# A change to a kernel

A Trainium2 kernel in Tile for eight cores. Each change is traced through the code before it is run; then its result is given, and at the end why.

## The inputs

From the reference program:

~~~python
kernel_name = 'mk_conv_seq_d2_conv_nchw128_bf2295'
~~~

The reference program's inputs, by name, type and shape, before any split over the cores:

~~~text
x: bfloat16 [4, 128, 64, 64]
L0_conv_Wq: bfloat16 [128, 128]
L0_conv_bq: bfloat16 [128]
L0_conv_Wk: bfloat16 [128, 128]
L0_conv_bk: bfloat16 [128]
L0_conv_Wv: bfloat16 [128, 128]
L0_conv_bv: bfloat16 [128]
L0_conv_Wo: bfloat16 [128, 128]
L0_conv_bo: bfloat16 [128]
L0_conv_gamma: bfloat16 [128]
L0_conv_beta: bfloat16 [128]
L1_conv_conv_spatial_w: bfloat16 [128, 128, 3, 3]
L1_conv_conv_spatial_b: bfloat16 [128]
L1_conv_conv_spectral_w: bfloat16 [256, 256, 1, 1]
L1_conv_conv_spectral_b: bfloat16 [256]
L1_conv_in_proj_w: bfloat16 [512, 128]
L1_conv_conv1d_w: bfloat16 [256, 1, 4]
L1_conv_conv1d_b: bfloat16 [256]
L1_conv_x_proj_w: bfloat16 [40, 256]
L1_conv_dt_proj_w: bfloat16 [256, 8]
L1_conv_dt_proj_b: bfloat16 [256]
L1_conv_A_log: bfloat16 [256, 16]
L1_conv_D: bfloat16 [256]
L1_conv_out_proj_w: bfloat16 [128, 256]
~~~

## The kernel

This version passes the check below.

~~~python
import numpy as np
import ml_dtypes
import concourse.bass as bass
import concourse.tile as tile
from concourse import mybir
F32 = mybir.dt.float32
BF16 = mybir.dt.bfloat16
AF = mybir.ActivationFunctionType
OP = mybir.AluOpType
GROUPS = [list(range(8))]
NTOK = 4096
T = 512
NCH = NTOK // T
HT = T // 2
NH = 4
NKB = NTOK // 128
SCALE = 32 ** -0.5
def input_shard_spec():
    return {"x": (("core_a", "core_b"), None, None, None)}
def _constants():
    hk = np.zeros(64)
    for w in range(1, 64, 2):
        hk[w] = 1.0 / np.tan(np.pi * w / 64) / 32
    i = np.arange(64)
    hm = hk[(i[None, :] - i[:, None]) % 64]
    hr = hk[(i[None, :] + i[:, None]) % 64]
    rr = ((i[None, :] + i[:, None]) % 64 == 0).astype(np.float64)
    z = np.zeros((64, 64))
    same = np.block([[hm, z], [z, hm]])
    mir_h = np.block([[z, hr], [hr, z]])
    mir_r = np.block([[z, rr], [rr, z]])
    ident = np.eye(128)
    ones0 = np.zeros((128, 128))
    ones0[0] = 1.0
    delta = np.zeros((128, 128))
    delta[0, 0] = 1.0
    delta[1, :64] = -hk
    cst = np.stack([ident, same, mir_h, mir_r, ones0, delta], axis=1)
    return cst.astype(ml_dtypes.bfloat16)
def kernel(tc, ins, outs):
    nc = tc.nc
    out = outs[0]
    pid = nc.partition_id()
    half = pid % 2
    pair = pid // 2
    nc.scalar.preload_act_table_set("natural_log_exp_and_others")
    cst_dram = nc.inline_tensor(_constants(), name="csts")
    ones512_dram = nc.inline_tensor(
        np.concatenate([np.ones((1, 512)), np.zeros((127, 512))]).astype(ml_dtypes.bfloat16), name="ones512")
    from contextlib import ExitStack
    with ExitStack() as es:
        cpool = es.enter_context(tc.sbuf_pool(name="consts", bufs=1))
        dpool = es.enter_context(tc.tile_pool(name="dram", bufs=2, space=bass.MemoryType.DRAM))
        wpool = es.enter_context(tc.sbuf_pool(name="work", bufs=2))
        spool_cm = tc.sbuf_pool(name="setup", bufs=1)
        spool = spool_cm.__enter__()
        ps_s = es.enter_context(tc.psum_pool(name="ps_s", bufs=2))
        ps_pv = es.enter_context(tc.psum_pool(name="ps_pv", bufs=1))
        ps_y = es.enter_context(tc.psum_pool(name="ps_y", bufs=1))
        ps_o = es.enter_context(tc.psum_pool(name="ps_o", bufs=2))
        def const(shape, dt, name):
            return cpool.tile(shape, dt, name=name, tag=name)
        def psum(name, dt=F32, n=512):
            return ps_o.tile([128, n], dt, name=name, tag="o")
        x_flat = ins["x"][0].rearrange("c h w -> c (h w)")
        xb = spool.tile([128, NTOK], BF16, name="xb", tag="xb", bufs=1)
        for i in range(4):
            nc.sync.dma_start(out=xb[:, i * 1024:(i + 1) * 1024], in_=x_flat[:, i * 1024:(i + 1) * 1024])
        xq = const([128, NCH, HT], BF16, "xq")
        nc.scalar.dma_start(
            out=xq[:],
            in_=x_flat.rearrange("c (k j t) -> c k j t", k=NCH, j=2)[:, :, bass.ds(half, 1), :].rearrange("c k j t -> c k (j t)"))
        wqkvo = const([128, 4, 128], BF16, "wqkvo")
        for i, nm in enumerate("qkvo"):
            nc.scalar.dma_start(out=wqkvo[:, i, :], in_=ins[f"L0_conv_W{nm}"][:, :])
        csts = const([128, 6, 128], BF16, "cst_sb")
        nc.sync.dma_start(out=csts[:], in_=cst_dram[:])
        ident, m_same, m_mirh, m_mirr, ones0, delta = (csts[:, i, :] for i in range(6))
        ones512 = const([128, 512], BF16, "ones512_sb")
        nc.sync.dma_start(out=ones512[:], in_=ones512_dram[:])
        vecs = const([128, 16], BF16, "vecs")
        vecf = const([128, 16], F32, "vecf")
        nc.gpsimd.memset(vecs[:], 0.0)
        col = lambda ap: ap.rearrange("(p o) -> p o", o=1)
        VQ, VK, VV, VG, VB, VSB, VBR, VBI, VDT, VD, VCO, VCX = range(12)
        for i, nm in ((VQ, "L0_conv_bq"), (VK, "L0_conv_bk"), (VV, "L0_conv_bv"), (VG, "L0_conv_gamma"), (VB, "L0_conv_beta"), (VSB, "L1_conv_conv_spatial_b")):
            nc.sync.dma_start(out=vecs[:, i:i + 1], in_=col(ins[nm][:]))
        dyn = lambda ap, h: ap[bass.ds(h * 128, 128)]
        other = 1 - half
        nc.sync.dma_start(out=vecs[:, VDT:VDT + 1], in_=col(dyn(ins["L1_conv_dt_proj_b"], half)))
        nc.sync.dma_start(out=vecs[:, VD:VD + 1], in_=col(dyn(ins["L1_conv_D"], half)))
        nc.vector.tensor_copy(vecf[:], vecs[:])
        kt = const([128, NTOK], BF16, "kt")
        v = const([128, NKB, NH, 33], BF16, "v")
        qt = spool.tile([128, NCH, HT], BF16, name="qt", tag="qt", bufs=1)
        qm = [const([128, NH, HT], BF16, f"qm{k}") for k in range(NCH)]
        nc.gpsimd.memset(v[:, :, :, 32:33], 1.0)
        for k in range(NCH):
            nc.gpsimd.memset(qm[k][:], 0.0)
        for i in range(8):
            pk = psum("pk")
            nc.tensor.matmul(pk[:], lhsT=wqkvo[:, 1, :], rhs=xb[:, i * 512:(i + 1) * 512], start=True, stop=True)
            nc.vector.tensor_scalar(out=kt[:, i * 512:(i + 1) * 512], in0=pk[:], scalar1=vecf[:, VK:VK + 1], scalar2=None, op0=OP.add)
            if i % 2 == 0:
                c = i // 2
                pq = psum("pq")
                nc.tensor.matmul(pq[:], lhsT=wqkvo[:, 0, :], rhs=xq[:, 2 * c:2 * c + 2, :].rearrange("p k t -> p (k t)"), start=True, stop=True)
                nc.vector.tensor_scalar(out=qt[:, 2 * c:2 * c + 2, :].rearrange("p k t -> p (k t)"), in0=pq[:], scalar1=vecf[:, VQ:VQ + 1], scalar2=None, op0=OP.add)
                for k in (2 * c, 2 * c + 1):
                    for h in range(NH):
                        nc.vector.tensor_copy(qm[k][32 * h:32 * h + 32, h, :], qt[32 * h:32 * h + 32, k, :])
            pv_ = psum("pvp")
            for b in range(4):
                nc.tensor.matmul(pv_[:, b * 128:(b + 1) * 128], lhsT=xb[:, (4 * i + b) * 128:(4 * i + b + 1) * 128], rhs=wqkvo[:, 2, :], start=True, stop=True)
            nc.scalar.copy(out=v[:, 4 * i:4 * i + 4, :, 0:32], in_=pv_[:].rearrange("p (b h d) -> p b h d", b=4, h=NH))
        def tr(dst, srcs):
            pt = ps_o.tile([128, len(srcs), 128], BF16, name="ptr", tag="o")
            for i, s in enumerate(srcs):
                p_in, f_in = s.shape
                nc.tensor.transpose(pt[0:f_in, i, 0:p_in], s, ident[0:p_in, 0:p_in])
            nc.vector.tensor_copy(dst, pt[0:dst.shape[0], :, 0:dst.shape[2]])
        stg = lambda shape, dt, name: spool.tile(shape, dt, name=name, tag=name, bufs=1)
        cw = stg([128, 128 * 9], BF16, "cw")
        nc.sync.dma_start(out=cw[:], in_=ins["L1_conv_conv_spatial_w"].rearrange("o c a b -> o (c a b)"))
        sw = stg([128, 2, 2, 128], BF16, "sw")
        for i in range(2):
            nc.sync.dma_start(out=sw[:, i].rearrange("p a b -> p (a b)"),
                              in_=ins["L1_conv_conv_spectral_w"][i * 128:(i + 1) * 128].rearrange("o c a b -> o (c a b)"))
        ipw = stg([128, 3, 128], BF16, "ipw")
        nc.sync.dma_start(out=ipw[:, 0, :], in_=dyn(ins["L1_conv_in_proj_w"], half))
        nc.sync.dma_start(out=ipw[:, 1, :], in_=dyn(ins["L1_conv_in_proj_w"], other))
        nc.sync.dma_start(out=ipw[:, 2, :], in_=ins["L1_conv_in_proj_w"][bass.ds(half * 128 + 256, 128)])
        c1w = stg([128, 2, 4], BF16, "c1w")
        c1f = stg([128, 2, 4], F32, "c1f")
        cbr = stg([1, 2, 128], BF16, "cbr")
        xpw = stg([40, 2, 128], BF16, "xpw")
        opw = stg([128, 128], BF16, "opw")
        for i, h in enumerate((half, other)):
            nc.sync.dma_start(out=c1w[:, i, :], in_=dyn(ins["L1_conv_conv1d_w"], h).rearrange("d o k -> d (o k)"))
            nc.sync.dma_start(out=cbr[:, i, :], in_=dyn(ins["L1_conv_conv1d_b"], h).rearrange("(o d) -> o d", o=1))
            nc.sync.dma_start(out=xpw[:, i, :], in_=ins["L1_conv_x_proj_w"][:, bass.ds(h * 128, 128)])
        nc.sync.dma_start(out=opw[:], in_=ins["L1_conv_out_proj_w"][:, bass.ds(half * 128, 128)])
        dpw = stg([128, 8], BF16, "dpw")
        nc.sync.dma_start(out=dpw[:], in_=dyn(ins["L1_conv_dt_proj_w"], half))
        alog = stg([128, 16], BF16, "alog")
        nc.sync.dma_start(out=alog[:], in_=dyn(ins["L1_conv_A_log"], half))
        nc.vector.tensor_copy(c1f[:], c1w[:])
        aneg = const([128, 16], F32, "aneg")
        nc.scalar.activation(aneg[:], alog[:], AF.Exp)
        nc.vector.tensor_scalar(out=aneg[:], in0=aneg[:], scalar1=-1.0, scalar2=None, op0=OP.mult)
        comb = stg([128, 4, 128], BF16, "comb")
        w11, w12, w21, w22 = sw[:, 0, 0, :], sw[:, 0, 1, :], sw[:, 1, 0, :], sw[:, 1, 1, :]
        for i, (a, b, op) in enumerate(((w12, w21, OP.subtract), (w12, w21, OP.add), (w11, w22, OP.subtract), (w11, w22, OP.add))):
            nc.vector.tensor_tensor(comb[:, i, :], a, b, op)
        nc.vector.tensor_scalar(out=comb[:, 0, :], in0=comb[:, 0, :], scalar1=0.25, scalar2=None, op0=OP.mult)
        nc.vector.tensor_scalar(out=comb[:, 1, :], in0=comb[:, 1, :], scalar1=-0.25, scalar2=None, op0=OP.mult)
        nc.vector.tensor_scalar(out=comb[:, 2:4, :], in0=comb[:, 2:4, :], scalar1=0.25, scalar2=None, op0=OP.mult)
        cwt = stg([128, 9, 128], BF16, "cwt")
        nc.vector.tensor_scalar(out=cwt[:], in0=cw[:].rearrange("p (c t) -> p t c", t=9), scalar1=0.5, scalar2=None, op0=OP.mult)
        nc.vector.tensor_tensor(cwt[:, 4, :], cwt[:, 4, :], comb[:, 3, :], OP.add)
        convw = const([128, 9, 128], BF16, "convw")
        tr(convw[:, 0:4, :], [cwt[:, i, :] for i in range(4)])
        tr(convw[:, 4:8, :], [cwt[:, i, :] for i in range(4, 8)])
        tr(convw[:, 8:9, :], [cwt[:, 8, :]])
        zw = const([128, 3, 128], BF16, "zw")
        tr(zw[:], [comb[:, i, :] for i in range(3)])
        ipk = stg([128, 2, 4, 128], BF16, "ipk")
        for i in range(2):
            for k in range(4):
                nc.vector.tensor_scalar(out=ipk[:, i, k, :], in0=ipw[:, i, :], scalar1=c1f[:, i, k:k + 1], scalar2=None, op0=OP.mult)
        xcw = const([128, 2, 4, 128], BF16, "xcw")
        for i in range(2):
            tr(xcw[:, i], [ipk[:, i, k, :] for k in range(4)])
        zpw = const([128, 1, 128], BF16, "zpw")
        tr(zpw[:], [ipw[:, 2, :]])
        opt = const([128, 1, 128], BF16, "opt")
        tr(opt[:], [opw[:]])
        xpt = const([128, 2, 128], BF16, "xpt")
        nc.gpsimd.memset(xpt[:], 0.0)
        tr(xpt[:, :, 0:40], [xpw[:, 0, :], xpw[:, 1, :]])
        dpt = const([128, 1, 128], BF16, "dpt")
        nc.gpsimd.memset(dpt[:], 0.0)
        tr(dpt[0:8], [dpw[:]])
        cbrow = const([128, 2, 128], BF16, "cbrow")
        nc.gpsimd.memset(cbrow[:], 0.0)
        nc.vector.tensor_copy(cbrow[0:1], cbr[:])
        diagd = const([128, 128], BF16, "diagd")
        nc.vector.tensor_scalar(out=diagd[:], in0=ident, scalar1=vecf[:, VD:VD + 1], scalar2=None, op0=OP.mult)
        hsb = const([128, 1], F32, "hsb")
        nc.vector.tensor_scalar(out=hsb[:], in0=vecf[:, VSB:VSB + 1], scalar1=0.5, scalar2=None, op0=OP.mult)
        sbrow = const([128, 128], BF16, "sbrow")
        nc.gpsimd.memset(sbrow[:], 0.0)
        for i in range(2):
            nc.sync.dma_start(out=sbrow[i:i + 1, :], in_=ins["L1_conv_conv_spectral_b"][i * 128:(i + 1) * 128].rearrange("(o d) -> o d", o=1))
        nc.vector.tensor_scalar(out=sbrow[0:2, :], in0=sbrow[0:2, :], scalar1=0.5, scalar2=None, op0=OP.mult)
        crow = const([128, 128], BF16, "crow")
        nc.gpsimd.memset(crow[:], 0.0)
        bor = stg([1, 128], BF16, "bor")
        nc.sync.dma_start(out=bor[:], in_=ins["L0_conv_bo"].rearrange("(o d) -> o d", o=1))
        bvm = stg([128, 128], BF16, "bvm")
        nc.gpsimd.memset(bvm[:], 0.0)
        nc.vector.tensor_copy(bvm[:, 0:1], vecs[:, VV:VV + 1])
        pc = psum("pc", n=128)
        nc.tensor.matmul(pc[:], lhsT=bvm[:], rhs=wqkvo[:, 3, :], start=True, stop=True)
        nc.vector.tensor_tensor(crow[0:1, :], pc[0:1, :], bor[:], OP.add)
        x1 = const([128, 3 + NTOK], BF16, "x1")
        nc.gpsimd.memset(x1[:, 0:3], 0.0)
        yg = const([128, NTOK], BF16, "yg")
        zt = const([128, 32, 3, 128], BF16, "zt")
        state = const([128, 16], F32, "state")
        nc.gpsimd.memset(state[:], 0.0)
        eps = const([128, 1], F32, "eps")
        nc.gpsimd.memset(eps[:], 1e-5)
        spool_cm.__exit__(None, None, None)
        mpool = es.enter_context(tc.sbuf_pool(name="mamba", bufs=2, reuse_waits="tile"))
        def attention(k):
            pv = ps_pv.tile([128, 2, NH, 33], F32, name="pv", tag="pv")
            for kb in range(NKB):
                s = ps_s.tile([128, NH, HT], F32, name="s", tag="s")
                for hh in range(2):
                    nc.tensor.matmul(s[:, 2 * hh:2 * hh + 2, :], lhsT=kt[:, kb * 128:(kb + 1) * 128],
                                     rhs=qm[k][:, 2 * hh:2 * hh + 2, :], start=True, stop=True)
                p = wpool.tile([128, NH, HT], BF16, name="p", tag="p", bufs=4)
                nc.scalar.activation(p[:], s[:], AF.Exp, scale=SCALE)
                for qb in range(2):
                    for h in range(NH):
                        nc.tensor.matmul(pv[:, qb, h, :], lhsT=p[:, h, qb * 128:(qb + 1) * 128], rhs=v[:, kb, h, :],
                                         start=(kb == 0 and qb == 0 and h == 0), stop=(kb == NKB - 1), skip_group_check=True)
            rec = wpool.tile([128, 2, NH, 1], F32, name="rec", tag="rec")
            nc.vector.reciprocal(rec[:], pv[:, :, :, 32:33])
            on = wpool.tile([128, 2, NH, 32], BF16, name="on", tag="on")
            nc.vector.tensor_tensor(on[:], pv[:, :, :, 0:32], rec[:].broadcast_to([128, 2, NH, 32]), OP.mult)
            ot = wpool.tile([128, 2, 128], BF16, name="ot", tag="ot")
            tr(ot[:], [on[:, qb].rearrange("p h d -> p (h d)") for qb in range(2)])
            yp = psum("yp", n=256)
            for qb in range(2):
                sl = yp[:, qb * 128:(qb + 1) * 128]
                nc.tensor.matmul(sl, lhsT=ot[:, qb, :], rhs=wqkvo[:, 3, :], start=True, stop=False)
                nc.tensor.matmul(sl, lhsT=xq[:, k, qb * 128:(qb + 1) * 128], rhs=ident, start=False, stop=False)
                nc.tensor.matmul(sl, lhsT=ones0, rhs=crow[:], start=False, stop=True)
            st = wpool.tile([128, 2, 6], F32, name="st", tag="st")
            mv = wpool.tile([128, 2, 2], F32, name="mv", tag="mv")
            rs = wpool.tile([128, 2, 1], F32, name="rs", tag="rs")
            for qb in range(2):
                nc.vector.bn_stats(st[:, qb, :], yp[:, qb * 128:(qb + 1) * 128])
                nc.vector.bn_aggr(mv[:, qb, :], st[:, qb, :])
            nc.scalar.activation(rs[:], mv[:, :, 1:2], AF.Ln, bias=eps[:])
            nc.scalar.activation(rs[:], rs[:], AF.Exp, scale=-0.5)
            xn = wpool.tile([128, 2, 128], BF16, name="xn", tag="xn")
            for qb in range(2):
                nc.vector.tensor_scalar(out=xn[:, qb, :], in0=yp[:, qb * 128:(qb + 1) * 128], scalar1=mv[:, qb, 0:1],
                                        scalar2=rs[:, qb, :], op0=OP.subtract, op1=OP.mult)
            xt = ps_o.tile([128, HT], BF16, name="xt", tag="o")
            for qb in range(2):
                nc.tensor.transpose(xt[:, qb * 128:(qb + 1) * 128], xn[:, qb, :], ident)
            xo = wpool.tile([128, HT], BF16, name="xo", tag="xo")
            nc.vector.tensor_scalar(out=xo[:], in0=xt[:], scalar1=vecf[:, VG:VG + 1], scalar2=vecf[:, VB:VB + 1], op0=OP.mult, op1=OP.add)
            xe = wpool.tile([128, 8, HT], BF16, name="xe", tag="xe")
            with tc.collective(replica_groups=GROUPS, shared_outs=[xe[:]], sems=1, stream="x") as cc:
                (recv,) = cc.sems
                inc = cc.remote_dma_broadcast_einops(xe[:], xo[:], remote_sem=recv, repeat="R p f -> S p R f")
                cc.wait_inc(recv, inc, acquire=[xe[:]])
            nc.gpsimd.tensor_copy(x1[:, 3 + k * T:3 + (k + 1) * T], xe[:].rearrange("p (b j) f -> p b (j f)", j=2)[:, bass.ds(pair, 1), :].squeeze(1))
        def mamba(k):
            base = 3 + k * T
            xm = mpool.tile([128, 3, T], BF16, name="xm", tag="xm", bufs=1)
            for i in range(3):
                px = psum("px")
                if i < 2:
                    for j in range(4):
                        nc.tensor.matmul(px[:], lhsT=xcw[:, i, j, :], rhs=x1[:, base - 3 + j:base - 3 + j + T], start=(j == 0), stop=False)
                    nc.tensor.matmul(px[:], lhsT=cbrow[:, i, :], rhs=ones512[:], start=False, stop=True)
                else:
                    nc.tensor.matmul(px[:], lhsT=zpw[:, 0, :], rhs=x1[:, base:base + T], start=True, stop=True)
                nc.vector.tensor_scalar(out=xm[:, i, :], in0=px[:], scalar1=-40.0, scalar2=None, op0=OP.max)
            sg = mpool.tile([128, 3, T], F32, name="sg", tag="sg", bufs=1)
            sb = mpool.tile([128, 3, T], BF16, name="sb", tag="sb", bufs=1)
            nc.scalar.activation(sg[:], xm[:], AF.Exp, scale=-1.0)
            nc.scalar.activation(sg[:], sg[:], AF.Ln, bias=1.0)
            nc.scalar.activation(sb[:], sg[:], AF.Exp, scale=-1.0)
            xs = mpool.tile([128, 3, T], BF16, name="xs", tag="xs", bufs=1)
            nc.vector.tensor_tensor(xs[:], xm[:], sb[:], OP.mult)
            pd = psum("pd")
            for i in range(2):
                nc.tensor.matmul(pd[:], lhsT=xpt[:, i, :], rhs=xs[:, i, :], start=(i == 0), stop=(i == 1))
            xd = mpool.tile([128, T], BF16, name="xd", tag="xd", bufs=1)
            nc.vector.tensor_copy(xd[:], pd[:])
            scr = dpool.tile([32, T], BF16, name="scr", tag="scr")
            nc.sync.dma_start(out=scr[:], in_=xd[8:40, :])
            bct = []
            for g in range(4):
                pr = []
                for w in range(2):
                    t_ = mpool.tile([128, 4, T], BF16, name="bc", tag=f"bc{w}", bufs=3)
                    src = scr[w * 16 + 4 * g:w * 16 + 4 * g + 4, :].rearrange("n t -> (n t)").partition_broadcast(128)
                    nc.sync.dma_start(out=t_[:].rearrange("p n t -> p (n t)"), in_=src)
                    pr.append(t_)
                bct.append(pr)
            pt = psum("pt")
            nc.tensor.matmul(pt[:], lhsT=dpt[:, 0, :], rhs=xd[:], start=True, stop=True)
            dtm = mpool.tile([128, T], F32, name="dtm", tag="dtm", bufs=1)
            nc.vector.tensor_scalar(out=dtm[:], in0=pt[:], scalar1=vecf[:, VDT:VDT + 1], scalar2=40.0, op0=OP.add, op1=OP.min)
            nc.scalar.activation(dtm[:], dtm[:], AF.Exp)
            nc.scalar.activation(dtm[:], dtm[:], AF.Ln, bias=1.0)
            dt = mpool.tile([128, T], F32, name="dt", tag="dt", bufs=1)
            nc.vector.scalar_tensor_tensor(out=dt[:], in0=pt[:], scalar=vecf[:, VDT:VDT + 1], in1=dtm[:], op0=OP.add, op1=OP.max)
            dtx = mpool.tile([128, T], BF16, name="dtx", tag="dtx", bufs=1)
            nc.vector.tensor_tensor(dtx[:], dt[:], xs[:, 0, :], OP.mult)
            py = ps_y.tile([128, T], F32, name="py", tag="py")
            nc.tensor.matmul(py[:], lhsT=diagd[:], rhs=xs[:, 0, :], start=True, stop=False)
            for g in range(4):
                da = mpool.tile([128, 4, T], F32, name="da", tag="da", bufs=2)
                for n in range(4):
                    nc.gpsimd.tensor_scalar(out=da[:, n, :], in0=dt[:], scalar1=aneg[:, 4 * g + n:4 * g + n + 1], scalar2=1.0, op0=OP.mult, op1=OP.mult)
                nc.scalar.activation(da[:], da[:], AF.Exp)
                db = mpool.tile([128, 4, T], BF16, name="db", tag="db")
                eng = nc.gpsimd if g % 2 else nc.vector
                eng.tensor_tensor(db[:], dtx[:].unsqueeze(1).broadcast_to([128, 4, T]), bct[g][0][:], OP.mult)
                h = mpool.tile([128, 4, T], BF16, name="h", tag="h")
                for n in range(4):
                    nc.vector.tensor_tensor_scan(h[:, n, :], da[:, n, :], db[:, n, :], state[:, 4 * g + n:4 * g + n + 1], OP.mult, OP.add)
                nc.gpsimd.tensor_copy(state[:, 4 * g:4 * g + 4], h[:, :, T - 1])
                hc = mpool.tile([128, 4, T], BF16, name="hc", tag="hc")
                nc.vector.tensor_tensor(hc[:], h[:], bct[g][1][:], OP.mult)
                for n in range(4):
                    nc.tensor.matmul(py[:], lhsT=ident, rhs=hc[:, n, :], start=False, stop=(g == 3 and n == 3))
            nc.vector.tensor_tensor(yg[:, k * T:(k + 1) * T], py[:], xs[:, 2, :], OP.mult)
            for t_ in range(4 * k, 4 * k + 4):
                pz = psum("pz", n=384)
                nc.tensor.matmul(pz[:], lhsT=x1[:, 3 + 128 * t_:3 + 128 * (t_ + 1)], rhs=zw[:].rearrange("p a b -> p (a b)"), start=True, stop=True)
                nc.vector.tensor_copy(zt[:, t_].rearrange("p a b -> p (a b)"), pz[:])
        def output(r0, r1):
            n = (r1 - r0) * 64
            po = psum("po", n=n)
            mm = []
            def add(o, lhsT, rhs):
                mm.append((o, lhsT, rhs))
            row = lambda r: (r - r0) * 64
            add(po[:], opt[:, 0, :], yg[:, r0 * 64:r1 * 64])
            for dy in (-1, 0, 1):
                lo, hi = max(r0, -dy), min(r1, 64 - dy)
                if hi <= lo:
                    continue
                for dx in (-1, 0, 1):
                    wgt = convw[:, (dy + 1) * 3 + dx + 1, :]
                    src = x1[:, 3 + (lo + dy) * 64:3 + (hi + dy) * 64]
                    dst = po[:, row(lo):row(hi)]
                    if dx:
                        a, b = (1, 64) if dx < 0 else (0, 63)
                        src = src.rearrange("p (r w) -> p r w", w=64)[:, :, a + dx:b + dx]
                        dst = dst.rearrange("p (r w) -> p r w", w=64)[:, :, a:b]
                    add(dst, wgt, src)
            for t_ in range(32):
                a, b = max(2 * t_, r0), min(2 * t_ + 2, r1)
                if a < b:
                    add(po[:, row(a):row(b)], zt[:, t_, 0, :], m_same[:, (a - 2 * t_) * 64:(b - 2 * t_) * 64])
                pieces = [(0, 0, 64, 128), (63, 63, 0, 64)] if t_ == 0 else [(63 - 2 * t_, 64 - 2 * t_, 0, 128)]
                for ra, rb, ca, cb in pieces:
                    lo, hi = max(ra, r0), min(rb + 1, r1)
                    if lo < hi:
                        cols = slice(ca + (lo - ra) * 64, ca + (hi - ra) * 64)
                        add(po[:, row(lo):row(hi)], zt[:, t_, 1, :], m_mirh[:, cols])
                        add(po[:, row(lo):row(hi)], zt[:, t_, 2, :], m_mirr[:, cols])
            if r0 == 0:
                add(po[:, 0:64], sbrow[:], delta[:, 0:64])
            for i, (o, l, r) in enumerate(mm):
                nc.tensor.matmul(o, lhsT=l, rhs=r, start=(i == 0), stop=(i == len(mm) - 1), skip_group_check=True)
            og = mpool.tile([128, n], BF16, name="og", tag="og")
            nc.vector.tensor_scalar(out=og[:], in0=po[:], scalar1=hsb[:], scalar2=None, op0=OP.add)
            oe = mpool.tile([128, 8, n], BF16, name="oe", tag="oe", bufs=1)
            with tc.collective(replica_groups=GROUPS, shared_outs=[oe[:]], sems=1, stream="o") as cc:
                (recv,) = cc.sems
                inc = cc.remote_dma_broadcast_einops(oe[:], og[:], remote_sem=recv, repeat="R p f -> S p R f")
                cc.wait_inc(recv, inc, acquire=[oe[:]])
            os_ = mpool.tile([128, 4, n], BF16, name="os_", tag="os_", bufs=1)
            pr = oe[:].rearrange("p (b j) f -> p b j f", j=2)
            nc.vector.tensor_tensor(os_[:], pr[:, :, 0, :], pr[:, :, 1, :], OP.add)
            nc.sync.dma_start(out=out.rearrange("b c h w -> c b (h w)")[:, :, r0 * 64:r1 * 64], in_=os_[:])
        rows = lambda g: (max(8 * g - 1, 0), min(8 * g + 7, 64))
        attention(0)
        for k in range(NCH):
            mamba(k)
            if k + 1 < NCH:
                attention(k + 1)
            if k >= 4:
                output(*rows(k))
                if k > 4:
                    output(*rows(8 - k))
        output(*rows(0))
        output(*rows(8))
~~~

## The check

Each version is built for the chip and then run in the instruction-level simulator with its race detector on. The run must end, and the outputs must be finite and agree with the reference within bounds. A version can fail by a data race, a semaphore race, a deadlock, NaN or inf, wrong values, a read of memory that it has not written, or a refusal by the build. The simulator fills memory that was never written with NaN and refuses most reads of bytes that still belong to an earlier tile. Tile gives a tile its slot at its first write; tiles of one tag take their slots in the order in which the code first writes them, while other ready work may be reordered; a deadlock over slots is found when the kernel is built.

## Change 1, to the kernel above

~~~diff
--- before.py
+++ after.py
@@ -9,9 +9,13 @@
 OP = mybir.AluOpType
 GROUPS = [list(range(8))]
 NTOK = 4096
-T = 512
-NCH = NTOK // T
-HT = T // 2
+LENS = [256, 512, 512, 512, 512, 512, 512, 512, 256]
+STARTS = [sum(LENS[:i]) for i in range(len(LENS))]
+NCH = len(LENS)
+TM = max(LENS)
+HM = TM // 2
+NQ = NTOK // 2
+THR = 60.0
 NH = 4
 NKB = NTOK // 128
 SCALE = 32 ** -0.5
@@ -35,7 +39,9 @@
     delta = np.zeros((128, 128))
     delta[0, 0] = 1.0
     delta[1, :64] = -hk
-    cst = np.stack([ident, same, mir_h, mir_r, ones0, delta], axis=1)
+    heads = np.kron(np.eye(4), np.ones((32, 32)))
+    ones = np.ones((128, 128))
+    cst = np.stack([ident, same, mir_h, mir_r, ones0, delta, heads, ones], axis=1)
     return cst.astype(ml_dtypes.bfloat16)
 def kernel(tc, ins, outs):
     nc = tc.nc
@@ -66,16 +72,15 @@
         xb = spool.tile([128, NTOK], BF16, name="xb", tag="xb", bufs=1)
         for i in range(4):
             nc.sync.dma_start(out=xb[:, i * 1024:(i + 1) * 1024], in_=x_flat[:, i * 1024:(i + 1) * 1024])
-        xq = const([128, NCH, HT], BF16, "xq")
-        nc.scalar.dma_start(
-            out=xq[:],
-            in_=x_flat.rearrange("c (k j t) -> c k j t", k=NCH, j=2)[:, :, bass.ds(half, 1), :].rearrange("c k j t -> c k (j t)"))
+        xq = const([128, NQ], BF16, "xq")
+        for st_, ln in zip(STARTS, LENS):
+            nc.gpsimd.dma_start(out=xq[:, st_ // 2:(st_ + ln) // 2], in_=x_flat[:, bass.ds(half * (ln // 2) + st_, ln // 2)])
         wqkvo = const([128, 4, 128], BF16, "wqkvo")
         for i, nm in enumerate("qkvo"):
             nc.scalar.dma_start(out=wqkvo[:, i, :], in_=ins[f"L0_conv_W{nm}"][:, :])
-        csts = const([128, 6, 128], BF16, "cst_sb")
+        csts = const([128, 8, 128], BF16, "cst_sb")
         nc.sync.dma_start(out=csts[:], in_=cst_dram[:])
-        ident, m_same, m_mirh, m_mirr, ones0, delta = (csts[:, i, :] for i in range(6))
+        ident, m_same, m_mirh, m_mirr, ones0, delta, m_heads, m_ones = (csts[:, i, :] for i in range(8))
         ones512 = const([128, 512], BF16, "ones512_sb")
         nc.sync.dma_start(out=ones512[:], in_=ones512_dram[:])
         vecs = const([128, 16], BF16, "vecs")
@@ -92,27 +97,98 @@
         nc.vector.tensor_copy(vecf[:], vecs[:])
         kt = const([128, NTOK], BF16, "kt")
         v = const([128, NKB, NH, 33], BF16, "v")
-        qt = spool.tile([128, NCH, HT], BF16, name="qt", tag="qt", bufs=1)
-        qm = [const([128, NH, HT], BF16, f"qm{k}") for k in range(NCH)]
+        qt = spool.tile([128, NQ], BF16, name="qt", tag="qt", bufs=1)
+        qmt = [const([128, NH, ln // 2], BF16, f"qm{k}") for k, ln in enumerate(LENS)]
         nc.gpsimd.memset(v[:, :, :, 32:33], 1.0)
         for k in range(NCH):
-            nc.gpsimd.memset(qm[k][:], 0.0)
+            nc.gpsimd.memset(qmt[k][:], 0.0)
+        def qproj(a, b):
+            pq = psum("pq")
+            nc.tensor.matmul(pq[:, 0:b - a], lhsT=wqkvo[:, 0, :], rhs=xq[:, a:b], start=True, stop=True)
+            nc.vector.tensor_scalar(out=qt[:, a:b], in0=pq[:, 0:b - a], scalar1=vecf[:, VQ:VQ + 1], scalar2=None, op0=OP.add)
+        def qmask(k, eng):
+            a, b = STARTS[k] // 2, (STARTS[k] + LENS[k]) // 2
+            for h in range(NH):
+                eng.tensor_copy(qmt[k][32 * h:32 * h + 32, h, :], qt[32 * h:32 * h + 32, a:b])
+        qproj(0, LENS[0] // 2)
+        qmask(0, nc.vector)
         for i in range(8):
             pk = psum("pk")
             nc.tensor.matmul(pk[:], lhsT=wqkvo[:, 1, :], rhs=xb[:, i * 512:(i + 1) * 512], start=True, stop=True)
             nc.vector.tensor_scalar(out=kt[:, i * 512:(i + 1) * 512], in0=pk[:], scalar1=vecf[:, VK:VK + 1], scalar2=None, op0=OP.add)
-            if i % 2 == 0:
-                c = i // 2
-                pq = psum("pq")
-                nc.tensor.matmul(pq[:], lhsT=wqkvo[:, 0, :], rhs=xq[:, 2 * c:2 * c + 2, :].rearrange("p k t -> p (k t)"), start=True, stop=True)
-                nc.vector.tensor_scalar(out=qt[:, 2 * c:2 * c + 2, :].rearrange("p k t -> p (k t)"), in0=pq[:], scalar1=vecf[:, VQ:VQ + 1], scalar2=None, op0=OP.add)
-                for k in (2 * c, 2 * c + 1):
-                    for h in range(NH):
-                        nc.vector.tensor_copy(qm[k][32 * h:32 * h + 32, h, :], qt[32 * h:32 * h + 32, k, :])
             pv_ = psum("pvp")
             for b in range(4):
                 nc.tensor.matmul(pv_[:, b * 128:(b + 1) * 128], lhsT=xb[:, (4 * i + b) * 128:(4 * i + b + 1) * 128], rhs=wqkvo[:, 2, :], start=True, stop=True)
-            nc.scalar.copy(out=v[:, 4 * i:4 * i + 4, :, 0:32], in_=pv_[:].rearrange("p (b h d) -> p b h d", b=4, h=NH))
+            nc.vector.tensor_copy(v[:, 4 * i:4 * i + 4, :, 0:32], pv_[:].rearrange("p (b h d) -> p b h d", b=4, h=NH))
+        def later_queries():
+            edges = [LENS[0] // 2]
+            while edges[-1] < NQ:
+                edges.append(min(edges[-1] + 512, NQ))
+            for a, b in zip(edges[:-1], edges[1:]):
+                qproj(a, b)
+            for k in range(1, NCH):
+                qmask(k, nc.gpsimd)
+        flag_i = const([128, 1], mybir.dt.int32, "flag_i")
+        flag_m = const([128, HM], mybir.dt.uint16, "flag_m")
+        oslow = const([128, NQ // 128, 128], BF16, "oslow")
+        nc.gpsimd.memset(oslow[:], 0.0)
+        def bound():
+            q2 = spool.tile([128, NQ], BF16, name="q2", tag="q2", bufs=1)
+            nc.gpsimd.tensor_tensor(q2[:], qt[:], qt[:], OP.mult)
+            qx = spool.tile([128, 8], F32, name="qx", tag="qx", bufs=1)
+            for i in range(NQ // 512):
+                pn = psum("pn")
+                nc.tensor.matmul(pn[:], lhsT=m_heads, rhs=q2[:, i * 512:(i + 1) * 512], start=True, stop=True)
+                nc.vector.reduce_max(qx[:, i:i + 1], pn[:], axis=mybir.AxisListType.X)
+            nc.vector.reduce_max(qx[:, 4:5], qx[:, 0:4], axis=mybir.AxisListType.X)
+            kx = spool.tile([128, 128], F32, name="kx", tag="kx", bufs=1)
+            nc.vector.tensor_reduce(kx[:, 0:1], kt[:], axis=mybir.AxisListType.X, op=OP.max, apply_absolute_value=True)
+            k2 = spool.tile([128, 128], BF16, name="k2", tag="k2", bufs=1)
+            nc.gpsimd.memset(k2[:], 0.0)
+            nc.vector.tensor_tensor(k2[:, 0:1], kx[:, 0:1], kx[:, 0:1], OP.mult)
+            pn = psum("pn2", n=128)
+            nc.tensor.matmul(pn[:], lhsT=m_heads, rhs=k2[:], start=True, stop=True)
+            nc.vector.tensor_scalar(out=kx[:, 1:2], in0=pn[:, 0:1], scalar1=1e15, scalar2=None, op0=OP.min)
+            nc.vector.tensor_scalar(out=qx[:, 5:6], in0=qx[:, 4:5], scalar1=1e15, scalar2=kx[:, 1:2], op0=OP.min, op1=OP.mult)
+            nc.vector.tensor_scalar(out=k2[:], in0=ident, scalar1=qx[:, 5:6], scalar2=None, op0=OP.mult)
+            pm = psum("pm", n=128)
+            nc.tensor.matmul(pm[:], lhsT=m_ones, rhs=k2[:], start=True, stop=True)
+            nc.vector.reduce_max(kx[:, 2:3], pm[:], axis=mybir.AxisListType.X)
+            nc.vector.tensor_scalar(out=flag_i[:], in0=kx[:, 2:3], scalar1=(THR / SCALE) ** 2, scalar2=None, op0=OP.is_gt)
+            nc.vector.tensor_scalar(out=flag_m[:], in0=kx[:, 2:3].broadcast_to([128, HM]), scalar1=(THR / SCALE) ** 2, scalar2=None, op0=OP.is_gt)
+        def guarded():
+            E = mybir.EngineType
+            fv = nc.values_load(flag_i[0:1, 0:1], engines=[E.PE, E.Activation, E.DVE], min_val=0, max_val=1)
+            with tc.If(fv > 0):
+                for k in range(NCH):
+                    for qb in range(LENS[k] // 256):
+                        blk = STARTS[k] // 256 + qb
+                        for h in range(NH):
+                            q_ = qmt[k][:, h, qb * 128:(qb + 1) * 128]
+                            mx = wpool.tile([128, 10], F32, name="mx", tag="mx")
+                            for j in range(8):
+                                sp = psum("sp")
+                                nc.tensor.matmul(sp[:], lhsT=q_, rhs=kt[:, j * 512:(j + 1) * 512], start=True, stop=True)
+                                nc.vector.reduce_max(mx[:, j:j + 1], sp[:], axis=mybir.AxisListType.X)
+                            nc.vector.reduce_max(mx[:, 8:9], mx[:, 0:8], axis=mybir.AxisListType.X)
+                            nc.vector.tensor_scalar(out=mx[:, 9:10], in0=mx[:, 8:9], scalar1=-SCALE, scalar2=None, op0=OP.mult)
+                            acc = wpool.tile([128, 34], F32, name="acc", tag="acc")
+                            nc.vector.memset(acc[:], 0.0)
+                            for j in range(8):
+                                sp = psum("sp")
+                                nc.tensor.matmul(sp[:], lhsT=q_, rhs=kt[:, j * 512:(j + 1) * 512], start=True, stop=True)
+                                pe_ = wpool.tile([128, 1024], BF16, name="pe_", tag="p", bufs=4)
+                                nc.scalar.activation(pe_[:, 0:512], sp[:], AF.Exp, bias=mx[:, 9:10], scale=SCALE)
+                                tp = ps_o.tile([128, 4, 128], BF16, name="tp", tag="o")
+                                for c in range(4):
+                                    nc.tensor.transpose(tp[:, c, :], pe_[:, c * 128:(c + 1) * 128], ident)
+                                nc.vector.tensor_copy(pe_[:, 512:1024], tp[:].rearrange("p c k -> p (c k)"))
+                                pa = psum("pa", n=64)
+                                for c in range(4):
+                                    nc.tensor.matmul(pa[:, 0:33], lhsT=pe_[:, 512 + c * 128:512 + (c + 1) * 128], rhs=v[:, 4 * j + c, h, :], start=(c == 0), stop=(c == 3))
+                                nc.vector.tensor_tensor(acc[:, 0:33], acc[:, 0:33], pa[:, 0:33], OP.add)
+                            nc.vector.reciprocal(acc[:, 33:34], acc[:, 32:33])
+                            nc.vector.tensor_scalar(out=oslow[:, blk, 32 * h:32 * h + 32], in0=acc[:, 0:32], scalar1=acc[:, 33:34], scalar2=None, op0=OP.mult)
         def tr(dst, srcs):
             pt = ps_o.tile([128, len(srcs), 128], BF16, name="ptr", tag="o")
             for i, s in enumerate(srcs):
@@ -211,121 +287,143 @@
         nc.gpsimd.memset(state[:], 0.0)
         eps = const([128, 1], F32, "eps")
         nc.gpsimd.memset(eps[:], 1e-5)
+        later_queries()
+        bound()
         spool_cm.__exit__(None, None, None)
         mpool = es.enter_context(tc.sbuf_pool(name="mamba", bufs=2, reuse_waits="tile"))
-        def attention(k):
-            pv = ps_pv.tile([128, 2, NH, 33], F32, name="pv", tag="pv")
-            for kb in range(NKB):
-                s = ps_s.tile([128, NH, HT], F32, name="s", tag="s")
-                for hh in range(2):
-                    nc.tensor.matmul(s[:, 2 * hh:2 * hh + 2, :], lhsT=kt[:, kb * 128:(kb + 1) * 128],
-                                     rhs=qm[k][:, 2 * hh:2 * hh + 2, :], start=True, stop=True)
-                p = wpool.tile([128, NH, HT], BF16, name="p", tag="p", bufs=4)
+        def scores(k):
+            hl = LENS[k] // 2
+            nk = HM // hl
+            nb = hl // 128
+            pv = ps_pv.tile([128, nb, NH, 33], F32, name="pv", tag="pv", padded_shape=[128, 2, NH, 33])
+            for kb in range(0, NKB, nk):
+                s = ps_s.tile([128, nk, NH, hl], F32, name="s", tag="s")
+                with tc.high_priority():
+                    if nk == 1:
+                        for hh in range(2):
+                            nc.tensor.matmul(s[:, 0, 2 * hh:2 * hh + 2, :], lhsT=kt[:, kb * 128:(kb + 1) * 128],
+                                             rhs=qmt[k][:, 2 * hh:2 * hh + 2, :], start=True, stop=True)
+                    else:
+                        for j in range(nk):
+                            nc.tensor.matmul(s[:, j], lhsT=kt[:, (kb + j) * 128:(kb + j + 1) * 128], rhs=qmt[k][:], start=True, stop=True)
+                p = wpool.tile([128, nk, NH, hl], BF16, name="p", tag="p", bufs=4)
                 nc.scalar.activation(p[:], s[:], AF.Exp, scale=SCALE)
-                for qb in range(2):
-                    for h in range(NH):
-                        nc.tensor.matmul(pv[:, qb, h, :], lhsT=p[:, h, qb * 128:(qb + 1) * 128], rhs=v[:, kb, h, :],
-                                         start=(kb == 0 and qb == 0 and h == 0), stop=(kb == NKB - 1), skip_group_check=True)
-            rec = wpool.tile([128, 2, NH, 1], F32, name="rec", tag="rec")
+                for j in range(nk):
+                    for qb in range(nb):
+                        for h in range(NH):
+                            nc.tensor.matmul(pv[:, qb, h, :], lhsT=p[:, j, h, qb * 128:(qb + 1) * 128], rhs=v[:, kb + j, h, :],
+                                             start=(kb + j + qb + h == 0), stop=(kb + j == NKB - 1), skip_group_check=True)
+            return pv
+        def finish(k, pv):
+            hl = LENS[k] // 2
+            nb = hl // 128
+            q0 = STARTS[k] // 2
+            wt = lambda shape, dt, name: wpool.tile(shape, dt, name=name, tag=f"{name}{nb}")
+            rec = wt([128, nb, NH, 1], F32, "rec")
             nc.vector.reciprocal(rec[:], pv[:, :, :, 32:33])
-            on = wpool.tile([128, 2, NH, 32], BF16, name="on", tag="on")
-            nc.vector.tensor_tensor(on[:], pv[:, :, :, 0:32], rec[:].broadcast_to([128, 2, NH, 32]), OP.mult)
-            ot = wpool.tile([128, 2, 128], BF16, name="ot", tag="ot")
-            tr(ot[:], [on[:, qb].rearrange("p h d -> p (h d)") for qb in range(2)])
-            yp = psum("yp", n=256)
-            for qb in range(2):
+            on = wt([128, nb, NH, 32], BF16, "on")
+            nc.vector.tensor_tensor(on[:], pv[:, :, :, 0:32], rec[:].broadcast_to([128, nb, NH, 32]), OP.mult)
+            nc.vector.copy_predicated(on[:].rearrange("p b h d -> p (b h d)"), flag_m[:, 0:hl],
+                                      oslow[:, q0 // 128:q0 // 128 + nb, :].rearrange("p b c -> p (b c)"))
+            ot = wt([128, nb, 128], BF16, "ot")
+            tr(ot[:], [on[:, qb].rearrange("p h d -> p (h d)") for qb in range(nb)])
+            yp = psum("yp", n=hl)
+            for qb in range(nb):
                 sl = yp[:, qb * 128:(qb + 1) * 128]
                 nc.tensor.matmul(sl, lhsT=ot[:, qb, :], rhs=wqkvo[:, 3, :], start=True, stop=False)
-                nc.tensor.matmul(sl, lhsT=xq[:, k, qb * 128:(qb + 1) * 128], rhs=ident, start=False, stop=False)
+                nc.tensor.matmul(sl, lhsT=xq[:, q0 + qb * 128:q0 + (qb + 1) * 128], rhs=ident, start=False, stop=False)
                 nc.tensor.matmul(sl, lhsT=ones0, rhs=crow[:], start=False, stop=True)
-            st = wpool.tile([128, 2, 6], F32, name="st", tag="st")
-            mv = wpool.tile([128, 2, 2], F32, name="mv", tag="mv")
-            rs = wpool.tile([128, 2, 1], F32, name="rs", tag="rs")
-            for qb in range(2):
+            st = wt([128, nb, 6], F32, "st")
+            mv = wt([128, nb, 2], F32, "mv")
+            rs = wt([128, nb, 1], F32, "rs")
+            for qb in range(nb):
                 nc.vector.bn_stats(st[:, qb, :], yp[:, qb * 128:(qb + 1) * 128])
                 nc.vector.bn_aggr(mv[:, qb, :], st[:, qb, :])
             nc.scalar.activation(rs[:], mv[:, :, 1:2], AF.Ln, bias=eps[:])
             nc.scalar.activation(rs[:], rs[:], AF.Exp, scale=-0.5)
-            xn = wpool.tile([128, 2, 128], BF16, name="xn", tag="xn")
-            for qb in range(2):
+            xn = wt([128, nb, 128], BF16, "xn")
+            for qb in range(nb):
                 nc.vector.tensor_scalar(out=xn[:, qb, :], in0=yp[:, qb * 128:(qb + 1) * 128], scalar1=mv[:, qb, 0:1],
                                         scalar2=rs[:, qb, :], op0=OP.subtract, op1=OP.mult)
-            xt = ps_o.tile([128, HT], BF16, name="xt", tag="o")
-            for qb in range(2):
+            xt = ps_o.tile([128, hl], BF16, name="xt", tag="o")
+            for qb in range(nb):
                 nc.tensor.transpose(xt[:, qb * 128:(qb + 1) * 128], xn[:, qb, :], ident)
-            xo = wpool.tile([128, HT], BF16, name="xo", tag="xo")
+            xo = wt([128, hl], BF16, "xo")
             nc.vector.tensor_scalar(out=xo[:], in0=xt[:], scalar1=vecf[:, VG:VG + 1], scalar2=vecf[:, VB:VB + 1], op0=OP.mult, op1=OP.add)
-            xe = wpool.tile([128, 8, HT], BF16, name="xe", tag="xe")
-            with tc.collective(replica_groups=GROUPS, shared_outs=[xe[:]], sems=1, stream="x") as cc:
+            xe = wpool.tile([128, 8 * HM], BF16, name="xe", tag="xe", bufs=1)[:, 0:8 * hl].rearrange("p (r f) -> p r f", r=8)
+            with tc.collective(replica_groups=GROUPS, shared_outs=[xe], sems=1, stream="x") as cc:
                 (recv,) = cc.sems
-                inc = cc.remote_dma_broadcast_einops(xe[:], xo[:], remote_sem=recv, repeat="R p f -> S p R f")
-                cc.wait_inc(recv, inc, acquire=[xe[:]])
-            nc.gpsimd.tensor_copy(x1[:, 3 + k * T:3 + (k + 1) * T], xe[:].rearrange("p (b j) f -> p b (j f)", j=2)[:, bass.ds(pair, 1), :].squeeze(1))
+                inc = cc.remote_dma_broadcast_einops(xe, xo[:], remote_sem=recv, repeat="R p f -> S p R f")
+                cc.wait_inc(recv, inc, acquire=[xe])
+            t0 = 3 + STARTS[k]
+            nc.gpsimd.tensor_copy(x1[:, t0:t0 + 2 * hl], xe.rearrange("p (b j) f -> p b (j f)", j=2)[:, bass.ds(pair, 1), :].squeeze(1))
         def mamba(k):
-            base = 3 + k * T
-            xm = mpool.tile([128, 3, T], BF16, name="xm", tag="xm", bufs=1)
+            T = LENS[k]
+            base = 3 + STARTS[k]
+            mt = lambda shape, dt, name, bufs=1: mpool.tile(shape, dt, name=name, tag=name, bufs=bufs, padded_shape=shape[:-1] + [TM])
+            xm = mt([128, 3, T], BF16, "xm")
             for i in range(3):
-                px = psum("px")
+                px = psum("px", n=T)
                 if i < 2:
                     for j in range(4):
                         nc.tensor.matmul(px[:], lhsT=xcw[:, i, j, :], rhs=x1[:, base - 3 + j:base - 3 + j + T], start=(j == 0), stop=False)
-                    nc.tensor.matmul(px[:], lhsT=cbrow[:, i, :], rhs=ones512[:], start=False, stop=True)
+                    nc.tensor.matmul(px[:], lhsT=cbrow[:, i, :], rhs=ones512[:, 0:T], start=False, stop=True)
                 else:
                     nc.tensor.matmul(px[:], lhsT=zpw[:, 0, :], rhs=x1[:, base:base + T], start=True, stop=True)
                 nc.vector.tensor_scalar(out=xm[:, i, :], in0=px[:], scalar1=-40.0, scalar2=None, op0=OP.max)
-            sg = mpool.tile([128, 3, T], F32, name="sg", tag="sg", bufs=1)
-            sb = mpool.tile([128, 3, T], BF16, name="sb", tag="sb", bufs=1)
+            sg = mt([128, 3, T], F32, "sg")
+            xs = mt([128, 3, T], BF16, "xs")
             nc.scalar.activation(sg[:], xm[:], AF.Exp, scale=-1.0)
             nc.scalar.activation(sg[:], sg[:], AF.Ln, bias=1.0)
-            nc.scalar.activation(sb[:], sg[:], AF.Exp, scale=-1.0)
-            xs = mpool.tile([128, 3, T], BF16, name="xs", tag="xs", bufs=1)
-            nc.vector.tensor_tensor(xs[:], xm[:], sb[:], OP.mult)
-            pd = psum("pd")
+            nc.scalar.activation(xs[:], sg[:], AF.Exp, scale=-1.0)
+            nc.vector.tensor_tensor(xs[:], xm[:], xs[:], OP.mult)
+            pd = psum("pd", n=T)
             for i in range(2):
                 nc.tensor.matmul(pd[:], lhsT=xpt[:, i, :], rhs=xs[:, i, :], start=(i == 0), stop=(i == 1))
-            xd = mpool.tile([128, T], BF16, name="xd", tag="xd", bufs=1)
+            xd = mt([128, T], BF16, "xd")
             nc.vector.tensor_copy(xd[:], pd[:])
-            scr = dpool.tile([32, T], BF16, name="scr", tag="scr")
+            scr = dpool.tile([32, T], BF16, name="scr", tag=f"scr{T}")
             nc.sync.dma_start(out=scr[:], in_=xd[8:40, :])
             bct = []
             for g in range(4):
                 pr = []
                 for w in range(2):
-                    t_ = mpool.tile([128, 4, T], BF16, name="bc", tag=f"bc{w}", bufs=3)
-                    src = scr[w * 16 + 4 * g:w * 16 + 4 * g + 4, :].rearrange("n t -> (n t)").partition_broadcast(128)
-                    nc.sync.dma_start(out=t_[:].rearrange("p n t -> p (n t)"), in_=src)
+                    t_ = mt([128, 4, T], BF16, f"bc{w}", 3)
+                    src = scr[w * 16 + 4 * g:w * 16 + 4 * g + 4, :].partition_broadcast(128)
+                    nc.sync.dma_start(out=t_[:], in_=src)
                     pr.append(t_)
                 bct.append(pr)
-            pt = psum("pt")
+            pt = psum("pt", n=T)
             nc.tensor.matmul(pt[:], lhsT=dpt[:, 0, :], rhs=xd[:], start=True, stop=True)
-            dtm = mpool.tile([128, T], F32, name="dtm", tag="dtm", bufs=1)
+            dtm = mt([128, T], F32, "dtm")
             nc.vector.tensor_scalar(out=dtm[:], in0=pt[:], scalar1=vecf[:, VDT:VDT + 1], scalar2=40.0, op0=OP.add, op1=OP.min)
             nc.scalar.activation(dtm[:], dtm[:], AF.Exp)
             nc.scalar.activation(dtm[:], dtm[:], AF.Ln, bias=1.0)
-            dt = mpool.tile([128, T], F32, name="dt", tag="dt", bufs=1)
+            dt = mt([128, T], F32, "dt")
             nc.vector.scalar_tensor_tensor(out=dt[:], in0=pt[:], scalar=vecf[:, VDT:VDT + 1], in1=dtm[:], op0=OP.add, op1=OP.max)
-            dtx = mpool.tile([128, T], BF16, name="dtx", tag="dtx", bufs=1)
+            dtx = mt([128, T], BF16, "dtx")
             nc.vector.tensor_tensor(dtx[:], dt[:], xs[:, 0, :], OP.mult)
             py = ps_y.tile([128, T], F32, name="py", tag="py")
             nc.tensor.matmul(py[:], lhsT=diagd[:], rhs=xs[:, 0, :], start=True, stop=False)
             for g in range(4):
-                da = mpool.tile([128, 4, T], F32, name="da", tag="da", bufs=2)
+                da = mt([128, 4, T], F32, "da", 2)
                 for n in range(4):
                     nc.gpsimd.tensor_scalar(out=da[:, n, :], in0=dt[:], scalar1=aneg[:, 4 * g + n:4 * g + n + 1], scalar2=1.0, op0=OP.mult, op1=OP.mult)
                 nc.scalar.activation(da[:], da[:], AF.Exp)
-                db = mpool.tile([128, 4, T], BF16, name="db", tag="db")
+                db = mt([128, 4, T], BF16, "db", 2)
                 eng = nc.gpsimd if g % 2 else nc.vector
                 eng.tensor_tensor(db[:], dtx[:].unsqueeze(1).broadcast_to([128, 4, T]), bct[g][0][:], OP.mult)
-                h = mpool.tile([128, 4, T], BF16, name="h", tag="h")
+                h = mt([128, 4, T], BF16, "h", 2)
                 for n in range(4):
                     nc.vector.tensor_tensor_scan(h[:, n, :], da[:, n, :], db[:, n, :], state[:, 4 * g + n:4 * g + n + 1], OP.mult, OP.add)
                 nc.gpsimd.tensor_copy(state[:, 4 * g:4 * g + 4], h[:, :, T - 1])
-                hc = mpool.tile([128, 4, T], BF16, name="hc", tag="hc")
+                hc = mt([128, 4, T], BF16, "hc", 2)
                 nc.vector.tensor_tensor(hc[:], h[:], bct[g][1][:], OP.mult)
                 for n in range(4):
                     nc.tensor.matmul(py[:], lhsT=ident, rhs=hc[:, n, :], start=False, stop=(g == 3 and n == 3))
-            nc.vector.tensor_tensor(yg[:, k * T:(k + 1) * T], py[:], xs[:, 2, :], OP.mult)
-            for t_ in range(4 * k, 4 * k + 4):
+            nc.vector.tensor_tensor(yg[:, STARTS[k]:STARTS[k] + T], py[:], xs[:, 2, :], OP.mult)
+        def ztiles(k):
+            for t_ in range(STARTS[k] // 128, (STARTS[k] + LENS[k]) // 128):
                 pz = psum("pz", n=384)
                 nc.tensor.matmul(pz[:], lhsT=x1[:, 3 + 128 * t_:3 + 128 * (t_ + 1)], rhs=zw[:].rearrange("p a b -> p (a b)"), start=True, stop=True)
                 nc.vector.tensor_copy(zt[:, t_].rearrange("p a b -> p (a b)"), pz[:])
@@ -336,7 +434,6 @@
             def add(o, lhsT, rhs):
                 mm.append((o, lhsT, rhs))
             row = lambda r: (r - r0) * 64
-            add(po[:], opt[:, 0, :], yg[:, r0 * 64:r1 * 64])
             for dy in (-1, 0, 1):
                 lo, hi = max(r0, -dy), min(r1, 64 - dy)
                 if hi <= lo:
@@ -363,28 +460,50 @@
                         add(po[:, row(lo):row(hi)], zt[:, t_, 2, :], m_mirr[:, cols])
             if r0 == 0:
                 add(po[:, 0:64], sbrow[:], delta[:, 0:64])
+            add(po[:], opt[:, 0, :], yg[:, r0 * 64:r1 * 64])
             for i, (o, l, r) in enumerate(mm):
                 nc.tensor.matmul(o, lhsT=l, rhs=r, start=(i == 0), stop=(i == len(mm) - 1), skip_group_check=True)
-            og = mpool.tile([128, n], BF16, name="og", tag="og")
+            og = mpool.tile([128, n], BF16, name="og", tag="og", padded_shape=[128, 512])
             nc.vector.tensor_scalar(out=og[:], in0=po[:], scalar1=hsb[:], scalar2=None, op0=OP.add)
-            oe = mpool.tile([128, 8, n], BF16, name="oe", tag="oe", bufs=1)
+            oe = mpool.tile([128, 8, n], BF16, name="oe", tag="oe", bufs=1, padded_shape=[128, 8, 512])
             with tc.collective(replica_groups=GROUPS, shared_outs=[oe[:]], sems=1, stream="o") as cc:
                 (recv,) = cc.sems
                 inc = cc.remote_dma_broadcast_einops(oe[:], og[:], remote_sem=recv, repeat="R p f -> S p R f")
                 cc.wait_inc(recv, inc, acquire=[oe[:]])
-            os_ = mpool.tile([128, 4, n], BF16, name="os_", tag="os_", bufs=1)
+            os_ = mpool.tile([128, 4, n], BF16, name="os_", tag="os_", bufs=1, padded_shape=[128, 4, 512])
             pr = oe[:].rearrange("p (b j) f -> p b j f", j=2)
             nc.vector.tensor_tensor(os_[:], pr[:, :, 0, :], pr[:, :, 1, :], OP.add)
             nc.sync.dma_start(out=out.rearrange("b c h w -> c b (h w)")[:, :, r0 * 64:r1 * 64], in_=os_[:])
-        rows = lambda g: (max(8 * g - 1, 0), min(8 * g + 7, 64))
-        attention(0)
+        def row_groups(k):
+            r1 = (STARTS[k] + LENS[k]) // 64
+            r0 = STARTS[k] // 64
+            last = r1 == 64
+            hi = (max(r0 - 1, 65 - r1), 64 if last else r1 - 1)
+            lo = (65 - r1 if not last else 0, min(65 - r0, hi[0]))
+            split = lambda a, b: [(i, min(i + 8, b)) for i in range(a, b, 8)] if b > a else []
+            return split(*lo), split(*hi)
+        done = []
+        pvt = scores(0)
+        guarded()
+        with tc.high_priority():
+            finish(0, pvt)
         for k in range(NCH):
+            lo, hi = row_groups(k)
+            done += lo + hi
+            last = k == NCH - 1
+            if last:
+                ztiles(k)
+                for r in lo:
+                    output(*r)
             mamba(k)
-            if k + 1 < NCH:
-                attention(k + 1)
-            if k >= 4:
-                output(*rows(k))
-                if k > 4:
-                    output(*rows(8 - k))
-        output(*rows(0))
-        output(*rows(8))
+            if not last:
+                pvt = scores(k + 1)
+                with tc.high_priority():
+                    finish(k + 1, pvt)
+                ztiles(k)
+                for r in lo + hi:
+                    output(*r)
+            else:
+                for r in hi:
+                    output(*r)
+        assert sorted(r for a, b in done for r in range(a, b)) == list(range(64)), done
~~~

### Trace

1. Hunks in order.
 - Constants: `LENS` has nine chunks (256, seven of 512, 256); `T` and `HT` become `TM=512` and `HM=256`. `csts` grows from 6 to 8 matrices.
 - Setup: `xq` becomes flat [128, 2048], filled by nine gpsimd DMAs. `qmt` is sized per chunk, with `qproj`, `qmask` and `later_queries`; `v` is evacuated on VectorE.
 - Guard: `flag_i`, `flag_m`, `oslow`, `bound()` and `guarded()` under `tc.If`.
 - `attention` splits into `scores` and `finish`: tags with suffix `nb`, `xe` with bufs=1, `copy_predicated`, high priority.
 - `mamba`: per-chunk `T`, padded tiles, `sb` removed, `scr{T}` tags. `ztiles` becomes separate.
 - `output`: the `yg` matmul moves from first to last; tiles are padded.
 - Driver: `row_groups`, `lo` and `hi`.

2. Chunk arithmetic. 256 + 7·512 + 256 = 4096. `STARTS` is 0, 256, 768, 1280, 1792, 2304, 2816, 3328, 3840. Queries per core start at half of that: 0, 128, 384, ..., 1920, ending at 2048. For chunk 1 the DMA source is `half * 256 + 256`, so half 1 reads 512..767. The gather `"p (b j) f -> p b (j f)"` puts half 0 then half 1 at `t0 = 3 + STARTS[k]`, the same split.

3. Query projection. `qproj(0, 128)` feeds `qmask(0, nc.vector)`. `later_queries` has edges 128, 640, 1152, 1664, 2048, the last trip 384 wide in a 512-column tile. Masks 1..8 read `qt` up to 2048, all written, and `qmt` is zeroed first. The code calls `later_queries()` before the setup pool exits, so `qt` is still alive.

4. `bound()` operands. Does every read have a writer? `qx[:, 0:4]` gets four reductions (2048/512), then columns 4 and 5. `kx` columns 0, 1, 2 are each written before their read. `k2` is zeroed, column 0 is filled, then the whole tile is rewritten after its matmul has read it, a hazard Tile tracks. GpSimd touches only `qt`, `q2` and `k2`, all SBUF; every PSUM read is on VectorE. The clamped product is at most 1e30, finite in bf16. Closed.

5. The flag and the branch. `flag_m` is uint16 beside bf16 `on` and `oslow`, equal widths. For `nb` 1 or 2 all three `copy_predicated` operands are `hl` wide and start at partition 0. With flag 0, `oslow` still holds its `memset` zero, and `on` keeps its values. The branch uses only matmul, transpose, vector and scalar activation, which are the three engines given to `values_load`. Taken, it subtracts the row maximum and writes every head and block 0..15 (chunk 8 gives 3840/256 = 15). `pe_` is 1024 bf16 = 2048 bytes, the size of `p`.

6. PSUM. `s` is [1,4,256] or [2,4,128] fp32: 4096 bytes, two banks, two buffers, so four. `pv` one, `py` one, tag `o` two: eight of eight. With `nk=2`, `s[:, j]` is 512 fp32, exactly one bank. `pv` starts only where `kb + j + qb + h == 0`; the other columns find cleared bits and overwrite, as the Trainium skill's PSUM page describes.

7. Does `output` still sum correctly? The first matmul is now a conv tap with dx = -1, covering columns 1..63 of each row. Its flag clears bits for the whole bank in all four quadrants. Later taps overwrite where the bit is clear and add where it is set, column by column; the final `yg` matmul adds over all of `po`. M is 128 throughout, so the per-quadrant bits do not mix. Could a disjoint-column matmul be moved ahead of the starting one? Tile tracks dependencies by bank, and two TensorE instructions to one bank get queue order. Closed.

8. Row groups. k=0..3 give empty ranges (k=3: hi starts 37, ends 27; lo is 37..37). k=4: hi 29..35. k=5: lo 21..29, hi 35..43. k=6: 13..21, 43..51. k=7: 5..13, 51..59. k=8: 0..5, 59..64. Together these are rows 0..63 once.
 Data for k=4: conv reads to row 35, below 36; mirrors of 29..34 are rows 30..35, zt tile at most 17 of 18 written. k=7 lo: mirrors 52..59, tile 29 of 30. k=8 lo runs before `mamba(8)`, but of chunk 8 it needs only tiles 30 and 31 from `ztiles(8)` just above, which read x1 from `finish(8)`; its `yg` rows 0..4 are from earlier chunks. Every read has a writer.

9. SBUF total, needed because the sum is near the limit; tiles rounded to 32 bytes per partition.
 Consts: 4096+1024+2048+1024+32+64 = 8288; kt 8192, v 8448, qm 16384 → 41312; flags and oslow 4640 → 45952; aneg 64, convw 2304, zw 768, xcw 2048 → 51136; zpw, opt, xpt, dpt, cbrow, diagd 2048 → 53184; hsb, sbrow, crow 544 → 53728; x1 8224, yg 8192, zt 24576, state and eps 96 → 94816.
 Work: p 8192, nb=2 tags 4416, nb=1 tags 2304, mx and acc 448, xe 4096 → 19456.
 Mamba: xm 3072, sg 6144, xs 3072, xd 1024, bc 24576, dtm 2048, dt 2048, dtx 1024, da 16384, db, h and hc 24576, og 2048, oe 8192, os_ 4096 → 98304.
 Sum 212576 against about 212,800, so only about 200 bytes remain. The same count before the change is 211840. It fits on the count, narrowly; the skill gives 208 KiB only as approximate. The setup pool, gone before mamba opens, is far smaller than 98304 even with `q2`.

10. Slots. Tag `o` in finish: ptr is released before `xt`, while `yp` lives until `xn`, so two slots suffice. In mamba, `pt` is held until `dt`, with nothing else in `o` needed between. Four `bc` pairs on three slots: the fourth DMA waits for g=0's readers, none of which needs it. High priority on `finish(k+1)` cannot take `o` slots ahead of `mamba(k)`, since first writes keep code order. No cycle.

11. `xe` with one buffer: could a peer overwrite it while the gpsimd copy still reads? It is declared in `shared_outs=[xe]`, and the collective carries ready signals for its outputs; `oe` has one buffer too, under the same declaration. All cores issue the same static order of collectives, and none lies inside the `If`. For hl=128 the slice starts at the same tile base on each core.

12. Padded tiles. With `padded_shape` a [128,4,256] tile may have row pitch 512, so flattening it would be unsafe; the `bc` DMA now uses `t_[:]` against a 3-D `partition_broadcast`. The remaining uses slice or keep dims. `xs` in place is ACT write, then VectorE read and write of equal addresses, which Tile orders.

13. Weighing. No certain fault appears. The residual risks are the margin of about 200 bytes and builder calls whose bodies are not shown (`values_load`, `copy_predicated`, `padded_shape`). The riskiest new access is the single `xe` buffer written by peers, closed by `shared_outs=[xe]` with the acquire on `wait_inc`. The forecast is a pass.

Verdict before the run: it passes the check (chance of passing: 80 in 100).

### Result

The version passed the check.

## Why change 1 passed

A near version read memory that it had not written, or went out of bounds:

~~~text
concourse.bass_interp.WorkerFailure: Worker process crashed during simulation: 1 (exit code 1), 2 (exit code 1), 3 (exit code 1), 4 (exit code 1), 5 (exit code 1), 6 (exit code 1), 7 (exit code 1), 8 (exit code 1)
Worker 1 raised RuntimeError: Attempt to read data for sbuf tensor oslow_264 (id: 27) accessed memory that's uninitialized
(The other workers' errors are in this exception's `raised`, and on stderr.)
~~~

From that version to this one:

~~~diff
--- before.py
+++ after.py
@@ -132,4 +132,5 @@
         flag_m = const([128, HM], mybir.dt.uint16, "flag_m")
         oslow = const([128, NQ // 128, 128], BF16, "oslow")
+        nc.gpsimd.memset(oslow[:], 0.0)
         def bound():
             q2 = spool.tile([128, NQ], BF16, name="q2", tag="q2", bufs=1)
~~~

The easiest place to break was `oslow`. Its only computed values come from the `tensor_scalar` in `guarded()`, which stands under `with tc.If(fv > 0):`. In `finish`, `nc.vector.copy_predicated(on[:]..., flag_m[:, 0:hl], oslow[...])` stands outside the branch and takes `oslow` as a source on every run. A zero mask keeps `on` unchanged, but the source is still an operand that is read.

`nc.gpsimd.memset(oslow[:], 0.0)` is what keeps this right: it writes all 16 blocks once, before either path, and Tile orders it before the reads. If the branch runs, its writes replace the zeros.

The near version differs from this one only by that line. Its message names the buffer, "sbuf tensor oslow_264", and "accessed memory that's uninitialized". The instruction is not named; the reader is the `copy_predicated`, since no other printed line reads `oslow`, and the branch was not taken, since a taken branch writes every head of all 16 blocks first.

The deciding rule follows from the message and the code together: the simulator counts a predicated copy's source as read even where the predicate is false. What a chip would do without the memset was not run.

The trace in hindsight. The forecast was right. Step 5 decided it: "`oslow` still holds its `memset` zero", though it only argued that `on` keeps its values and did not say that the masked source counts as read. Step 13 named `xe` as the riskiest new access; the run that failed concerned `oslow`.

Step 7 is false in one phrase: "M is 128 throughout, so the per-quadrant bits do not mix" holds, but "covering columns 1..63 of each row" fails for the group starting at row 0, where `lo = max(r0, -dy)` is 1, so the first tap skips row 0. The sum is unaffected.

Step 9's margin of about 200 bytes rests on rounding and a limit that the code does not print; the build's acceptance settles that it fits. Steps 10 and 11 lean on unseen builder behaviour; the build's acceptance settles step 10, and the pass settles step 11 for the simulator.

To carry over. When a tile is computed only under a runtime branch but a predicated copy outside it takes the tile as source, check that every byte has an unconditional write first, because the simulator checks the source even where the mask is false.
